# Routed-expert phase: pacing of the row scatters, row loads issued one tile earlier, and the tile loop on the tensor engine rotated with a single weight wait per tile

A Trainium2 kernel in raw Bass, reviewed for correctness before it was run.

## The reference

~~~python
import numpy as np
import jax
import jax.numpy as jnp
def _softmax(x, axis=-1):
    return jax.nn.softmax(x, axis=axis)
def _gelu(x):
    return jax.nn.gelu(x, approximate=True)
def _silu(x):
    return jax.nn.silu(x)
def _sigmoid(x):
    return jax.nn.sigmoid(x)
def _layernorm(x, axis=-1, eps=1e-05):
    m = jnp.mean(x, axis=axis, keepdims=True)
    v = jnp.var(x, axis=axis, keepdims=True)
    return (x - m) / jnp.sqrt(v + eps)
def _scatter_add(tgt, idx, src, axis=0):
    return tgt.at[idx].add(src)
def _segment_sum(src, seg, n):
    return jax.ops.segment_sum(src, seg, n)
kernel_name = 'mk_flamingo_gated_d1_seqx_r4_4d35fd'
def setup_inputs(seed: int=0):
    np.random.seed(seed)
    _w = jnp.asarray
    def _rec_inputs():
        import jax
        import jax.numpy as jnp
        _rk = jax.random.key(seed)
        x = 7.22e-05 + 1 * jax.random.normal(jax.random.fold_in(_rk, 1), (16, 128, 512), jnp.float32)
        _lenS = 128 - jax.random.randint(jax.random.fold_in(_rk, 7), (16,), 0, max(1, 128 // 4) + 1, jnp.int32)
        _lenS2 = 128 - jax.random.randint(jax.random.fold_in(_rk, 8), (16,), 0, max(1, 128 // 4) + 1, jnp.int32)
        _ctx_2048P = jax.random.normal(jax.random.fold_in(_rk, 11), (16, 16, 512), jnp.float32)
        _ctx_2048c = jax.random.dirichlet(jax.random.fold_in(_rk, 511), 0.3 * jnp.ones((16,), jnp.float32), (16, 128))
        _ctx_2048t = jnp.einsum('bsk,bkd->bsd', _ctx_2048c, _ctx_2048P)
        _ctx_2048t = _ctx_2048t * jax.lax.rsqrt(jnp.mean(jnp.square(_ctx_2048t)) + 1e-12) * 0.953939
        ctx_2048 = 4.13588e-05 + 0.999923 * (_ctx_2048t + 0.3 * jax.random.normal(jax.random.fold_in(_rk, 611), (16, 128, 512), jnp.float32))
        _g = jax.random.normal(jax.random.fold_in(_rk, 9001), (2, 1), jnp.float32)
        _g = jnp.sign(_g) * jnp.maximum(jnp.abs(_g), 1.0) + (_g == 0) * 1.0
        g_xattn = _g[0]
        g_ffn = _g[1]
        return (x, ctx_2048, g_xattn, g_ffn)
    x, ctx_2048, g_xattn, g_ffn = _rec_inputs()
    def _L0_xattn_setup():
        import jax, jax.numpy as jnp
        import numpy as np
        N_HEAD = 8
        key = jax.random.key(seed)
        k1, k2, k3 = jax.random.split(key, 3)
        b, d, m = (4, 256, 512)
        c, n = (256, 512)
        q = jax.random.normal(k1, (b, d, m), dtype=jnp.float32)
        k = jax.random.normal(k2, (d // d * b, d, n), dtype=jnp.float32).reshape(b, d, n)
        v = jax.random.normal(k3, (b, c, n), dtype=jnp.float32)
        return {'q': q, 'k': k, 'v': v}
    _L0_xattn_all = _L0_xattn_setup()
    _L0_xattn_in = {k: v for k, v in _L0_xattn_all.items() if k in ()}
    del _L0_xattn_all
    def _L0_ffn_setup():
        import jax, jax.numpy as jnp
        import numpy as np
        B, S, H = (2, 256, 512)
        E, F = (16, 256)
        TOP_K = 4
        SH_F = 1408
        key = jax.random.key(seed)
        ks = jax.random.split(key, 9)
        sc = 0.02
        return {'hidden_states': jax.random.normal(ks[0], (B, S, H), dtype=jnp.float32), 'w_router': jax.random.normal(ks[1], (H, E), dtype=jnp.float32) * sc, 'w_gate': jax.random.normal(ks[2], (E, H, F), dtype=jnp.float32) * sc, 'w_up': jax.random.normal(ks[3], (E, H, F), dtype=jnp.float32) * sc, 'w_down': jax.random.normal(ks[4], (E, F, H), dtype=jnp.float32) * sc, 'w_sh_gate': jax.random.normal(ks[5], (H, SH_F), dtype=jnp.float32) * sc, 'w_sh_up': jax.random.normal(ks[6], (H, SH_F), dtype=jnp.float32) * sc, 'w_sh_down': jax.random.normal(ks[7], (SH_F, H), dtype=jnp.float32) * sc, 'w_sh_expert_gate': jax.random.normal(ks[8], (H, 1), dtype=jnp.float32) * sc}
    _L0_ffn_all = _L0_ffn_setup()
    _L0_ffn_in = {k: v for k, v in _L0_ffn_all.items() if k in ('w_router', 'w_gate', 'w_up', 'w_down', 'w_sh_gate', 'w_sh_up', 'w_sh_down', 'w_sh_expert_gate')}
    del _L0_ffn_all
    return {'x': x, 'ctx_2048': ctx_2048, 'g_xattn': g_xattn, 'g_ffn': g_ffn, 'L0_ffn_w_router': _L0_ffn_in['w_router'], 'L0_ffn_w_gate': _L0_ffn_in['w_gate'], 'L0_ffn_w_up': _L0_ffn_in['w_up'], 'L0_ffn_w_down': _L0_ffn_in['w_down'], 'L0_ffn_w_sh_gate': _L0_ffn_in['w_sh_gate'], 'L0_ffn_w_sh_up': _L0_ffn_in['w_sh_up'], 'L0_ffn_w_sh_down': _L0_ffn_in['w_sh_down'], 'L0_ffn_w_sh_expert_gate': _L0_ffn_in['w_sh_expert_gate']}
def reference(x, ctx_2048, g_xattn, g_ffn, L0_ffn_w_router, L0_ffn_w_gate, L0_ffn_w_up, L0_ffn_w_down, L0_ffn_w_sh_gate, L0_ffn_w_sh_up, L0_ffn_w_sh_down, L0_ffn_w_sh_expert_gate):
    import jax
    import jax.numpy as jnp
    def _L0_xattn_ref(q, k, v):
        import jax, jax.numpy as jnp
        import numpy as np
        N_HEAD = 8
        b, d, m = q.shape
        c = v.shape[1]
        h = N_HEAD
        qh = q.reshape(b * h, d // h, m)
        kh = k.reshape(b * h, d // h, -1)
        vh = v.reshape(b * h, c // h, -1)
        scale = 1.0 / jnp.sqrt(jnp.asarray(d // h, dtype=q.dtype))
        qk = jnp.einsum('bdm,bdn->bmn', qh, kh) * scale
        sm = jax.nn.softmax(qk, axis=-1)
        ret = jnp.einsum('bmn,bcn->bcm', sm, vh)
        return ret.reshape(b, c, m)
    def _L0_ffn_ref(hidden_states, w_router, w_gate, w_up, w_down, w_sh_gate, w_sh_up, w_sh_down, w_sh_expert_gate):
        import jax, jax.numpy as jnp
        import numpy as np
        B, S, H = (2, 256, 512)
        E, F = (16, 256)
        TOP_K = 4
        SH_F = 1408
        b, s, h = hidden_states.shape
        x = hidden_states.reshape(-1, h)
        router_logits = x @ w_router
        probs = jax.nn.softmax(router_logits, axis=-1)
        topk_w, topk_ids = jax.lax.top_k(probs, TOP_K)
        topk_w = topk_w / jnp.sum(topk_w, axis=-1, keepdims=True)
        combine = jnp.sum(jax.nn.one_hot(topk_ids, E, dtype=x.dtype) * topk_w[..., None], axis=1)
        g = jnp.einsum('th,ehf->tef', x, w_gate)
        u = jnp.einsum('th,ehf->tef', x, w_up)
        act = jax.nn.silu(g) * u
        act = act * combine[:, :, None]
        moe_out = jnp.einsum('tef,efh->th', act, w_down)
        sg = jax.nn.silu(x @ w_sh_gate) * (x @ w_sh_up)
        shared = sg @ w_sh_down
        gate = jax.nn.sigmoid(x @ w_sh_expert_gate)
        out = moe_out + gate * shared
        return out.reshape(b, s, h)
    x = x + jnp.tanh(g_xattn[0]) * _L0_xattn_ref(_layernorm(x, axis=-1), ctx_2048, ctx_2048)
    x = x + jnp.tanh(g_ffn[0]) * _L0_ffn_ref(_layernorm(x, axis=-1), L0_ffn_w_router, L0_ffn_w_gate, L0_ffn_w_up, L0_ffn_w_down, L0_ffn_w_sh_gate, L0_ffn_w_sh_up, L0_ffn_w_sh_down, L0_ffn_w_sh_expert_gate)
    return x
_drawn_inputs = setup_inputs
def setup_inputs(seed=0):
    import zlib
    import numpy as np
    out = dict(_drawn_inputs(seed))
    spreads = {}
    factors = {'L0_ffn_w_router': 4.691,
     'L0_ffn_w_gate': 4.178,
     'L0_ffn_w_up': 4.091,
     'L0_ffn_w_down': 4.087,
     'L0_ffn_w_sh_expert_gate': 8.0}
    for name, (base, spread) in spreads.items():
        noise = np.random.default_rng([zlib.crc32(name.encode()), seed]).standard_normal(out[name].shape)
        drawn = base * np.exp(spread * noise) if base else spread * noise
        out[name] = jnp.asarray(drawn.astype(out[name].dtype))
    for name, factor in factors.items():
        out[name] = (out[name] * factor).astype(out[name].dtype)
    return out
~~~

## The kernel before

This version passed the check below.

Parts that the change does not touch are left out, as marked.

~~~python
from contextlib import ExitStack
import concourse.bass as bass
from concourse import mybir
F32 = mybir.dt.float32
F32R = mybir.dt.float32r
U32 = mybir.dt.uint32
I32 = mybir.dt.int32
ALU = mybir.AluOpType
ACT = mybir.ActivationFunctionType
AX_X = mybir.AxisListType.X
P = 128
class Group:
    def __init__(self, q, r):
        self.q, self.r, self.g = q, r, 4 * r + q
    def known(self):
        return isinstance(self.r, int)
    def at_least(self, n):
        return not self.known() or self.g >= n
    def before(self, n):
        return not self.known() or self.g < n
class Chunk:
    BEFORE_EXPERTS = 4
# ... lines 23 to 35 left out
    def last_tile(self):
        return self.tile(self.ex.NT - 1, self.tiles - 1)
# ... lines 38 to 40 left out
class Experts:
    TERMS = ((0, 0), (1, 0), (0, 1))
    PIECE = 1024
# ... lines 44 to 85 left out
def gated_block(nc, x, ctx_in, g_xattn, g_ffn, w_router, w_gate, w_up, w_down, ws_gate, ws_up, ws_down, w_eg, out):
    B, TOK, D = x.shape
    NE, _, FE = w_gate.shape
    FS = ws_gate.shape[1]
    HEADS = 8
    HD = TOK // HEADS
    HG = 4
    GR = HG * HD
    NG = B * HEADS // HG
    KC = D // P
    SCALE = float(HD) ** -0.5
    EPS = 1e-5
    PAD = 96
    TOP = 4
    NCOL = NE + 1
    assert TOK == P and D == 512 and KC == 4 and HG * 32 == P and NG == 32 and FE == 256 and TOP == KC
    with ExitStack() as whole:
        def sem(name):
            return whole.enter_context(nc.semaphore(name))
        def held(stack, name, shape, dt=F32):
            return stack.enter_context(nc.sbuf_tensor(name, shape, dt))
# ... lines 107 to 117 left out
        score_ps = whole.enter_context(nc.psum_tensor("score_ps", [P, 2, 2, D], F32))
# ... lines 119 to 121 left out
        ps = lambda name, shape, dt=F32: attn.enter_context(nc.psum_tensor(name, shape, dt))
# ... lines 123 to 161 left out
        halves = {n: nc.dram_tensor(f"{n}_dram", (B, HEADS, HD, D), F32, kind="Internal").ap()
                  for n in ("q_hi", "q_lo", "k_hi", "k_lo")}
        yn_dram = nc.dram_tensor("yn_dram", (B, TOK, D), F32, kind="Internal").ap()
# ... lines 165 to 215 left out
        def _(sp):
            def load_rows(b, j, waits):
                if waits:
                    sp.wait_ge(xn_done, b - 1)
# ... lines 220 to 255 left out
            def keep_y(b, j):
                sp.wait_ge(yn_done, b + 1)
                sp.dma_start(y_all[:, bass.ds(b * D, D)], x_res[j][:, :]).then_inc(y_kept[j], 16)
                sp.dma_start(yn_dram[b], yn[:, :]).then_inc(yn_stored, 16)
            def slot(s):
# ... lines 261 to 287 left out
        def _(pool):
# ... lines 289 to 294 left out
            def prepare(b, j, n):
# ... lines 296 to 301 left out
                pool.tensor_scalar(flat(xn[j]), x_in[j], mean_var[j][:, 0:1], rstd[j][:, 0:1],
                                   ALU.subtract, ALU.mult).then_inc(xn_done, 1)
                lower_queries(b, j)
            def lower_queries(b, j):
# ... lines 306 to 341 left out
            for i in range(3):
                pool.wait_ge(ex.w_hi_done, i + 1)
                pool.tensor_tensor(first_chunk.piece(ex.half(0, 1), i), first_chunk.piece(w_raw, i),
                                   first_chunk.piece(ex.half(0, 0), i).bitcast(F32), ALU.subtract).then_inc(ex.w_lo_done, 1)
            reciprocal_deviation(B - 1)
            split_yn(B - 1)
# ... lines 348 to 404 left out
        def _(dve):
# ... lines 406 to 408 left out
            def first_variance(b, j):
                dve.bn_aggr(mean_var[j][:, :], bn[:, j, :]).then_inc(mv_done, 1)
                dve.wait_ge(mv_done, b + 1)
                dve.tensor_scalar(var_eps[j][:, :], mean_var[j][:, 1:2], EPS, None, ALU.add).then_inc(ve_done, 1)
            fix_rows(dve, q_stack, 1)
            for j in range(2):
# ... lines 415 to 418 left out
                dve.tensor_scalar(flat(xn[j]), x_in[j], mean_var[j][:, 0:1], rstd[j][:, 0:1],
                                  ALU.subtract, ALU.mult).then_inc(xn_done, 1)
                dve.wait_ge(q_hi_done, j + 1)
                dve.tensor_tensor(q_lo[j], xn[j][:, :, :], q_hi[j].bitcast(F32), ALU.subtract).then_inc(q_lo_done, 1)
# ... lines 423 to 445 left out
            def normalise(q, g, b):
# ... lines 447 to 453 left out
                dve.tensor_tensor(dst, view[:, :, :, 0:HD], recip[:, :, :, :].to_broadcast([P, KC, HG, HD]),
                                  ALU.mult).then_inc(norm_done, 1)
            def residual(b, j, n):
                dve.wait_ge(back_done, b + 1)
                dve.wait_ge(res_loaded[j], 16 * n + 16)
                dve.scalar_tensor_tensor(out=x_res[j][:, :], in0=m_ps[:, :], scalar=tanh_g[:, 0:1], in1=x_res[j][:, :],
                                         op0=ALU.mult, op1=ALU.add).then_inc(y_done, 1)
                dve.wait_ge(y_done, b + 1)
                dve.bn_stats(bn2[:, :], x_res[j][:, :]).then_inc(bn2_done, 1)
            def variance(b):
                dve.bn_aggr(mean_var2[:, :], bn2[:, :]).then_inc(mv2_done, 1)
                dve.wait_ge(mv2_done, b + 1)
                dve.tensor_scalar(var_eps2[:, :], mean_var2[:, 1:2], EPS, None, ALU.add).then_inc(ve2_done, 1)
            def normed(b, j):
                dve.wait_ge(rstd2_done, b + 1)
# ... lines 469 to 471 left out
                dve.tensor_scalar(yn[:, :], x_res[j][:, :], mean_var2[:, 0:1], rstd2[:, 0:1],
                                  ALU.subtract, ALU.mult).then_inc(yn_done, 1)
            def upper_half(b):
                dve.wait_ge(yn32_done, b + 1)
                dve.tensor_scalar(yn_t[:, 0, :, bass.ds(b * TOK, TOK)], yn32[:, :, :], 1.0, None, ALU.mult).then_inc(ynhi_done, 1)
            def batch_of_previous(s):
                return 2 * s.r + (s.q + 1) // 2 - 1
# ... lines 479 to 530 left out
        def _(pe):
# ... lines 532 to 583 left out
            ORDER = (("TSTSTSTSV", "TSTSOTSTSV", "TSTSMTSTSV", "TSTSBTSTSV"),
                     ("TSTSSSTTV", "TSTSOTSTSVN", "TSTSMTSTSV", "TSTSSSTTV"))
            def slot(s):
                q, g, r = s.q, s.g, s.r
                q1, q2 = (q + 1) % 4, (q + 2) % 4
                for c in range(KC):
                    j = n = 0
                    for step in ORDER[q % 2][c]:
# ... lines 592 to 614 left out
                        elif step == "M" and s.before(NG - 1):
                            if has_late(s):
                                pe.wait_ge(yn32_done, batch_late(s) + 1)
                            elif s.at_least(1):
                                pe.wait_ge(norm_done, g)
                            else:
                                pe.wait_ge(vt_done, 1)
                            values_and_maxima(q1, g + 1, 2 * r + (q + 1) // 2)
# ... lines 623 to 636 left out
            by_values(3, NG - 1, KC - 1)
            pe.wait_ge(ex.w_lo_done, 1)
            pe.wait_ge(ynlo_done, 8)
            pe.wait_ge(max_done, 8 * NG)
            ex.first_products(pe, first_chunk, 0, 0, 0)
            pe.wait_ge(yn32_done, B - 1)
            outputs_t(NG - 1)
            pe.wait_ge(ex.w_lo_done, 2)
            ex.first_products(pe, first_chunk, 0, 0, 1)
            pe.wait_ge(norm_done, NG)
# ... lines 647 to 653 left out
def experts(nc, whole, sem, ex, y_all, yn_dram, ident, w_r, tanh_g, out):
    B, TOK, D = out.shape
    NE, FE, KC, SPAN, NT, HALF = ex.NE, ex.FE, ex.KC, ex.SPAN, ex.NT, ex.HALF
    TT = SPAN // TOK
    TOP = 4
    NCOL = NE + 1
    NSH = ex.FS // FE
    NTILE = B * TOP + NE - 1
    ROWS = NTILE * P
    FIRST = Chunk.BEFORE_EXPERTS
    BUFFER = 6 * ex.PIECE
    assert HALF == P and NSH == 5 and FE == 2 * P and NT == 4 and TT == 4 and TOK == P and B == NE
    stack = whole.enter_context(ExitStack())
    def held(at, name, shape, dt=F32):
        return at.enter_context(nc.sbuf_tensor(name, shape, dt))
    sb = lambda name, shape, dt=F32: held(stack, name, shape, dt)
    ps = lambda name, shape, dt=F32: stack.enter_context(nc.psum_tensor(name, shape, dt))
    w_raw, w_split, g_ps, u_ps = ex.w_raw, ex.w_split, ex.g_ps, ex.u_ps
    RING = 10
    with ExitStack() as place:
        hit = held(place, "hit", [P, TOP, NE * B])
        part = held(place, "part", [P, TOP, NE * B])
        logits_t = held(place, "logits_t", [P, SPAN])
        logits = held(place, "logits", [P, B, NCOL])
        ids = held(place, "ids", [P, NE, B])
        bound = held(place, "bound", [P, NE, 16])
        restart = held(place, "restart", [P, NE * B])
        before = held(place, "before", [P, P])
        ones = held(place, "ones", [P, P])
        upto = held(place, "upto", [P, NE * B])
    with ExitStack() as place:
        ring = [held(place, f"ring{i}", [P, D]) for i in range(RING)]
    with ExitStack() as place:
        stage = [held(place, f"stage{i}", [P, D]) for i in range(4)]
        x_split = [held(place, f"x_split{i}", [P, 2, KC, P], F32R) for i in range(2)]
# ... lines 689 to 693 left out
    hid = [sb(f"hid{i}", [P, SPAN]) for i in range(2)]
    w_top = sb("w_top", [P, B, TOP])
    pos = sb("pos", [P, TOP * B], U32)
    tables = sb("tables", [1, 2 * P], I32)
    ends = sb("ends", [P, NE], I32)
    col = sb("col", [P, B])
    th_gate = sb("th_gate", [P, B])
    top_v = sb("top_v", [P, B, 8])
    top_i = sb("top_i", [P, B, 8], U32)
    top_f = sb("top_f", [P, B, TOP])
    less = sb("less", [P, B, TOP])
    e_top = sb("e_top", [P, B, TOP])
    e_sum = sb("e_sum", [P, B, 1])
    e_rec = sb("e_rec", [P, B, 1])
    few = [sb(f"few{i}", [P, NE]) for i in range(4)]
    sign = sb("sign", [P, NE])
    number = sb("number", [P, 1])
    row2 = sb("row2", [P, 2])
    zero = sb("zero", [P, D])
    d_ps = [ps(f"d_ps{i}", [P, D]) for i in range(4)]
    xs_dram = nc.dram_tensor("xs_dram", (ROWS, D), F32, kind="Internal").ap()
    res_dram = nc.dram_tensor("res_dram", (ROWS, D), F32, kind="Internal").ap()
    w_loaded, w_fetched, w_hi_done, w_lo_done, g_done, u_done = ex.w_loaded, ex.w_fetched, ex.w_hi_done, ex.w_lo_done, ex.g_done, ex.u_done
    s_const, s_route, s_routed, s_etop, s_thg = (sem(n) for n in ("s_fconst", "s_route", "s_routed", "s_etop", "s_thg"))
    th_done, gated_done, hid_done, h_hi_done, h_lo_done = (sem(n) for n in ("th_done", "gated_done", "hid_done", "h_hi_done", "h_lo_done"))
# ... lines 719 to 723 left out
    staged = [sem(f"staged{i}") for i in range(4)]
    scattered = [sem(f"scattered{i}") for i in range(4)]
    x_loaded = [sem(f"xs_loaded{i}") for i in range(2)]
    res_stored = [sem(f"res_stored{i}") for i in range(2)]
    xt_done, xhi_done, xlo_done = sem("xt_done"), sem("xhi_done"), sem("xlo_done")
    gu_done, eth_done, egated_done, ehid_done = sem("gu_done"), sem("eth_done"), sem("egated_done"), sem("ehid_done")
    ht_done, hthi_done, htlo_done = sem("ht_done"), sem("hthi_done"), sem("htlo_done")
# ... lines 731 to 734 left out
    shared = [Chunk(n, ex) for n in range(1 + NSH)]
    early, late = shared[:FIRST], shared[FIRST:]
    ADDED = (1, 2, 2, 2, 2, 2, 2, 3)
    TILES_A = early[-1].last_tile() + 1
    UNITS_A = NT * FIRST
# ... lines 740 to 742 left out
    def tiles_in_turn(eng, one):
        for i in range(2):
            one(i, i)
        with eng.Fori(1, (NTILE - 3) // 2) as r:
            for j in range(2):
                one(2 * r + j, j)
        for i in range(NTILE - 3, NTILE):
            one(i, i % 2)
    def first_two(i):
        return isinstance(i, int) and i < 2
    def ahead(i):
        return not isinstance(i, int) or i + 2 < NTILE
    block = whole.enter_context(nc.Block())
    @block.sync
    def _(sp):
        sp.wait_ge(w_lo_done, 3 * early[1].order)
        ex.load_chunk(sp, early[1], w_loaded)
        sp.wait_ge(s_zero, 1)
        sp.dma_start(xs_dram.rearrange("(p r) d -> p r d", p=P),
                     zero[:, :].rearrange("p (o d) -> p o d", o=1).to_broadcast([P, NTILE, D])).then_inc(cleared, 16)
        sp.wait_ge(w_lo_done, 3 * early[2].order)
        ex.load_chunk(sp, early[2], w_loaded)
        sp.wait_ge(w_lo_done, 3 * early[3].order)
        ex.load_chunk(sp, early[3], w_loaded)
        sp.wait_ge(pos_done, 1)
        for b in range(B):
            if b >= 4:
                sp.wait_ge(scattered[b % 4], 64 * (b // 4))
            sp.dma_start(stage[b % 4][:, :], yn_dram[b]).then_inc(staged[b % 4], 16)
        for j in range(4):
            sp.wait_ge(scattered[j], 64 * (B // 4))
        def load_rows(i, j):
            sp.dma_start(x_rows[j][:, :], xs_dram[bass.ds(i * P, P), :]).then_inc(x_loaded[j], 16)
        def store_rows(i, j):
            sp.wait_ge(res_done, i + 1)
            sp.dma_start(res_dram[bass.ds(i * P, P), :], res[j][:, :]).then_inc(res_stored[j], 16)
        def tile(i, j):
            if ahead(i):
                sp.wait_ge(xt_done, i + 1)
                load_rows(i + 2, j)
            if not (isinstance(i, int) and i == 0):
                store_rows(i - 1, 1 - j)
        for i in range(2):
            load_rows(i, i)
        tiles_in_turn(sp, tile)
        store_rows(NTILE - 1, (NTILE - 1) % 2)
        rows = out.rearrange("b p d -> p b d")
        for t in range(NT - 1):
            sp.wait_ge(acc_done, 4 * (NT * NSH + t) + 4)
            sp.dma_start(rows[:, t * TT:(t + 1) * TT, :],
                         y_all[:, t * TT * D:(t + 1) * TT * D].rearrange("p (b d) -> p b d", b=TT)).then_inc(out_stored, 16)
        for b in range(B - TT, B):
            sp.wait_ge(acc_done, NT * NT * NSH + b + 1)
            sp.dma_start(out[b], y_all[:, b * D:(b + 1) * D]).then_inc(out_stored, 16)
        sp.wait_ge(out_stored, 16 * (NT - 1 + TT))
    @block.gpsimd
    def _(pool):
        def split(order):
            if order < FIRST:
                pool.wait_ge(w_loaded, 48 * order + 48)
            else:
                pool.wait_ge(w_fetched, 48 * (order - FIRST) + 48)
            for i in range(3):
                raw = w_raw[:, i * ex.PIECE:(i + 1) * ex.PIECE]
                hi, lo = (ex.half(order % 2, a)[:, i * ex.PIECE:(i + 1) * ex.PIECE] for a in range(2))
                pool.tensor_copy(hi, raw).then_inc(w_hi_done, 1)
                pool.wait_ge(w_hi_done, 3 * order + i + 1)
                pool.tensor_tensor(lo, raw, hi.bitcast(F32), ALU.subtract).then_inc(w_lo_done, 1)
        def load(order):
            pool.wait_ge(w_lo_done, 3 * order)
            if order < FIRST + NE:
                ex.load_expert(pool, order - FIRST, w_fetched)
            else:
                ex.load_chunk(pool, late[order - FIRST - NE], w_fetched)
        def scatter(b):
            pool.wait_ge(staged[b % 4], 16 * (b // 4) + 16)
            for k in range(TOP):
                n = k * B + b
                pool.indirect_dma_start(out=xs_dram[:, :], out_offset=bass.IndirectOffsetOnAxis(ap=pos[:, n:n + 1], axis=0),
                                        in_=stage[b % 4][:, :], in_offset=None,
                                        bounds_check=ROWS - 1).then_inc(scattered[b % 4], 16)
        def gather(b):
            for k in range(TOP):
                n, i = k * B + b, (4 * b + k) % RING
                if 4 * b + k >= RING:
                    pool.wait_ge(added, 4 * b + k - RING + 1)
                pool.indirect_dma_start(out=ring[i][:, :], out_offset=None, in_=res_dram[:, :],
                                        in_offset=bass.IndirectOffsetOnAxis(ap=pos[:, n:n + 1], axis=0),
                                        bounds_check=ROWS - 1).then_inc(gathered[i], 16)
        pool.memset(zero[:, :], 0.0).then_inc(s_zero, 1)
        pool.iota(ids[:, :, :], pattern=[[1, NE], [0, B]], base=0, channel_multiplier=0,
                  allow_small_or_imprecise_dtypes=True).then_inc(s_const, 1)
        pool.iota(bound[:, :, :], pattern=[[0, NE], [P, 16]], base=0, channel_multiplier=0,
                  allow_small_or_imprecise_dtypes=True).then_inc(s_const, 1)
        pool.iota(number[:, :], pattern=[[0, 1]], base=0, channel_multiplier=1,
                  allow_small_or_imprecise_dtypes=True).then_inc(s_const, 1)
        pool.memset(ones[:, :], 1.0).then_inc(s_const, 1)
        pool.memset(restart[:, :], 1.0).then_inc(s_const, 1)
        pool.memset(sign[:, :], 1.0).then_inc(s_const, 1)
        pool.wait_ge(s_const, 6)
        pool.memset(restart[:, :].rearrange("p (e b) -> p e b", b=B)[:, :, 0:1], 0.0).then_inc(s_const, 1)
        pool.memset(sign[:, :].rearrange("p (e o) -> p e o", o=2)[:, :, 1:2], -1.0).then_inc(s_const, 1)
        pool.memset(bound[:, :, 0:1], -1.0).then_inc(s_const, 1)
        pool.affine_select(out=before[:, :], in_=ones[:, :], compare_op=ALU.is_gt, fill=0.0,
                           base=0, pattern=[[1, P]], channel_multiplier=-1).then_inc(s_const, 1)
        def scatter_beside(n, units):
            for x in units:
                pool.wait_ge(g_done, 2 * x - 3)
                for b in range(n, n + 2):
                    scatter(b)
                n += 2
        split(1)
        pool.wait_ge(d_done, 16)
        split(2)
        pool.wait_ge(pos_done, 1)
        pool.wait_ge(cleared, 16)
        scatter_beside(0, (6, 7))
        pool.wait_ge(d_done, 16 * 2)
        split(3)
        load(4)
        scatter_beside(4, (8, 9, 10, 11))
        pool.wait_ge(d_done, 16 * 3)
        split(4)
        load(5)
        scatter_beside(12, (12, 13))
        pool.wait_ge(d_done, 16 * 4)
        split(5)
        pool.wait_ge(tables_done, 1)
        for e in range(2, NE + 1):
            load(FIRST + e)
            past = pool.value_load(ends[0:1, e - 2:e - 1], min_val=1, max_val=NTILE + 1)
            pool.wait_ge(tile_done, past)
            pool.sem_inc(w_free, 1)
            pool.wait_ge(w_free, e - 1)
            split(FIRST + e)
        load(FIRST + NE + 1)
        for j in range(2):
            pool.wait_ge(res_stored[j], 16 * ((NTILE + 1 - j) // 2))
        for b in range(4):
            gather(b)
        split(FIRST + NE + 1)
        for b in range(4, B):
            gather(b)
    @block.scalar
    def _(act):
        def hidden(c):
            for t in range(NT):
                for f in range(c.tiles):
                    y, i, x = c.tile(t, f), c.slot(t, f), c.unit(t)
                    act.wait_ge(g_done, y + 1)
                    if y >= 2:
                        act.wait_ge(hid_done, y - 1)
# ... lines 895 to 908 left out
        def upper_rows(i, j):
            act.wait_ge(xt_done, i + 1)
            if not first_two(i):
                act.wait_ge(gu_done, i - 1)
            act.activation(x_split[j][:, 0, :, :].rearrange("p k t -> p (k t)"), xt_ps[j], ACT.Copy).then_inc(xhi_done, 1)
        def result(i, j):
            act.wait_ge(tile_done, i + 2)
            if not first_two(i):
                act.wait_ge(res_stored[j], 16 * ((i - j) // 2) if isinstance(i, int) else 16 * half_of(i, j))
            act.activation(res[j][:, :], o_ps[j][:, :], ACT.Copy).then_inc(res_done, 1)
        def half_of(i, j):
            return pair[0] - (1 if j == 1 else 0)
        def tile(i, j):
            act.wait_ge(gu_done, i + 1)
            if not first_two(i):
                act.wait_ge(ehid_done, i - 1)
            act.activation(e_th[j], gu_ps[j][:, 0:FE], ACT.Tanh, scale=0.5).then_inc(eth_done, 1)
# ... lines 926 to 946 left out
        result(NTILE - 1, (NTILE - 1) % 2)
        act.wait_ge(ehid_done, NTILE)
        for c in late:
            hidden(c)
    @block.vector
    def _(dve):
# ... lines 953 to 973 left out
        def places():
# ... lines 975 to 977 left out
            dve.wait_ge(s_routed, n_steps[0])
            step(dve.tensor_copy(top_f[:, :, :], top_i[:, :, 0:TOP]))
        def weights():
            dve.wait_ge(s_etop, 1)
            step(dve.tensor_reduce(e_sum[:, :, :].rearrange("p b o -> p (b o)"), e_top[:, :, :], AX_X, ALU.add))
            step(dve.reciprocal(e_rec[:, :, :], e_sum[:, :, :]))
            step(dve.tensor_scalar(e_rec[:, :, :], e_rec[:, :, :], tanh_g[:, 1:2], None, ALU.mult))
            step(dve.tensor_tensor(w_top[:, :, :], e_top[:, :, :], e_rec[:, :, :].to_broadcast([P, B, TOP]), ALU.mult))
        def chosen():
            dve.wait_ge(s_const, 10)
            for k in range(TOP):
                across = top_f[:, :, k:k + 1].rearrange("p b o -> p o b").to_broadcast([P, NE, B])
                dve.tensor_tensor(hit[:, k, :].rearrange("p (e b) -> p e b", b=B), ids[:, :, :], across,
                                  ALU.is_equal).then_inc(s_routed, 1)
            n_steps[0] += TOP
            dve.wait_ge(s_routed, n_steps[0])
            for k in range(2):
                dve.tensor_tensor(part[:, k, :], hit[:, 2 * k, :], hit[:, 2 * k + 1, :], ALU.add).then_inc(s_routed, 1)
            n_steps[0] += 2
            dve.wait_ge(s_routed, n_steps[0])
            dve.tensor_tensor(part[:, 2, :], part[:, 0, :], part[:, 1, :], ALU.add).then_inc(mask_done, 1)
        def ranks():
            dve.wait_ge(ranked, 1)
            total, within = d_ps[3][:, 0:NE * B], d_ps[3][:, NE * B:2 * NE * B]
            step(dve.tensor_tensor_scan(upto[:, :], restart[:, :], total, 0.0, ALU.mult, ALU.add))
            step(dve.tensor_tensor(part[:, 0, :], upto[:, :], total, ALU.subtract))
            dve.tensor_tensor(part[:, 1, :], part[:, 0, :], within, ALU.add).then_inc(rank_kept, 1)
        def positions():
            dve.wait_ge(rank_kept, 1)
            count = upto[:, :].rearrange("p (e b) -> p e b", b=B)[:, :, B - 1:B]
            tiles, end, start, rows = few
            step(dve.tensor_tensor(part[:, 0, :].rearrange("p (e j) -> p e j", j=16), count.to_broadcast([P, NE, 16]),
                                   bound[:, :, :], ALU.is_gt))
            step(dve.tensor_reduce(tiles[:, :], part[:, 0, :].rearrange("p (e j) -> p e j", j=16), AX_X, ALU.add))
            step(dve.tensor_tensor_scan(end[:, :], ones[:, 0:NE], tiles[:, :], 0.0, ALU.mult, ALU.add))
            step(dve.tensor_tensor(start[:, :], end[:, :], tiles[:, :], ALU.subtract))
            step(dve.scalar_tensor_tensor(out=part[:, 2, :].rearrange("p (e b) -> p e b", b=B),
                                          in0=start[:, :].rearrange("p (e o) -> p e o", o=1).to_broadcast([P, NE, B]),
                                          scalar=float(P), in1=part[:, 1, :].rearrange("p (e b) -> p e b", b=B),
                                          op0=ALU.mult, op1=ALU.add))
            for k in range(TOP):
                dve.tensor_tensor(hit[:, k, :], hit[:, k, :], part[:, 2, :], ALU.mult).then_inc(s_routed, 1)
            n_steps[0] += TOP
            dve.wait_ge(s_routed, n_steps[0])
            step(dve.tensor_reduce(upto[:, 0:TOP * B].rearrange("p (k b) -> p k b", b=B),
                                   hit[:, :, :].rearrange("p k (e b) -> p k b e", b=B), AX_X, ALU.add))
            dve.tensor_copy(pos[:, :], upto[:, 0:TOP * B]).then_inc(pos_done, 1)
        def tile_tables():
            tiles, end, past, odd = few
            step(dve.tensor_scalar(past[:, :], end[:, :], number[:, 0:1], None, ALU.is_le))
            step(dve.tensor_tensor(odd[:, :], past[:, :], sign[:, :], ALU.mult))
            step(dve.tensor_reduce(row2[:, 0:1], past[:, 0:NE - 1], AX_X, ALU.add))
            step(dve.tensor_reduce(row2[:, 1:2], odd[:, 0:NE - 1], AX_X, ALU.add))
            step(dve.tensor_scalar(row2[:, 0:1], row2[:, 0:1], 3.0, float(3 * FIRST + 2), ALU.mult, ALU.add))
            step(dve.tensor_scalar(row2[:, 1:2], row2[:, 1:2], float(BUFFER if FIRST % 2 == 0 else -BUFFER),
                                   float(0 if FIRST % 2 == 0 else BUFFER), ALU.mult, ALU.add))
            dve.tensor_scalar(ends[:, :], end[:, :], 1.0, None, ALU.add).then_inc(row2_done, 1)
        def keep_tables():
            dve.wait_ge(row2_turned, 1)
            dve.tensor_copy(tables[0:1, :], d_ps[3][0:1, 0:2 * P]).then_inc(tables_done, 1)
        def accumulate(c, t):
            x = c.unit(t)
            for i in range(TT):
                dve.wait_ge(d_done, 4 * x + i + 1)
                if x >= 4:
                    dve.wait_ge(acc_done, 4 * x + i - 15)
                b, since = t * TT + i, x - UNITS_A
                if 0 <= since and b < sum(ADDED[:since + 1]):
                    dve.wait_ge(added, 4 * b + 4)
                y_b = y_all[:, b * D:(b + 1) * D]
                dve.scalar_tensor_tensor(out=y_b, in0=d_ps[i][:, :], scalar=col[:, b:b + 1],
                                         in1=y_b, op0=ALU.mult, op1=ALU.add).then_inc(acc_done, 1)
        def add_rows(b, x):
            dve.wait_ge(acc_done, 4 * x)
            y_b = y_all[:, b * D:(b + 1) * D]
            for k in range(TOP):
                i = (4 * b + k) % RING
                dve.wait_ge(gathered[i], 16 * ((4 * b + k) // RING) + 16)
                if k:
                    dve.wait_ge(added, 4 * b + k)
                dve.scalar_tensor_tensor(out=y_b, in0=ring[i][:, :], scalar=w_top[:, b, k:k + 1], in1=y_b,
                                         op0=ALU.mult, op1=ALU.add).then_inc(added, 1)
        def hidden(c, t):
            for f in range(c.tiles):
                y, i = c.tile(t, f), c.slot(t, f)
                dve.wait_ge(th_done, y + 1)
                dve.scalar_tensor_tensor(out=th[i][:, :], in0=th[i][:, :], scalar=1.0, in1=g_ps[i],
                                         op0=ALU.add, op1=ALU.mult).then_inc(gated_done, 1)
                dve.wait_ge(gated_done, y + 1)
                dve.wait_ge(u_done, y + 1)
                if y >= 2:
                    dve.wait_ge(h_hi_done, y - 1)
                dve.scalar_tensor_tensor(out=hid[i][:, :], in0=th[i][:, :], scalar=0.5, in1=u_ps[i],
                                         op0=ALU.mult, op1=ALU.mult).then_inc(hid_done, 1)
        def lower_hidden(c, t):
            for f in range(c.tiles):
                y, i = c.tile(t, f), c.slot(t, f)
# ... lines 1075 to 1077 left out
        def routing(n, t):
# ... lines 1079 to 1082 left out
            elif (n, t) == (0, 3):
                weights()
                chosen()
            elif (n, t) == (1, 1):
# ... lines 1087 to 1112 left out
        def tile(i, j):
            dve.wait_ge(eth_done, i + 1)
            dve.scalar_tensor_tensor(out=e_th[j], in0=e_th[j], scalar=1.0, in1=gu_ps[j][:, 0:FE],
                                     op0=ALU.add, op1=ALU.mult).then_inc(egated_done, 1)
            dve.wait_ge(egated_done, i + 1)
            if not first_two(i):
                dve.wait_ge(ht_done, i - 1)
            dve.scalar_tensor_tensor(out=e_hid[j], in0=e_th[j], scalar=0.5, in1=gu_ps[j][:, FE:2 * FE],
                                     op0=ALU.mult, op1=ALU.mult).then_inc(ehid_done, 1)
            if ahead(i):
                lower_rows(i + 2, j)
# ... lines 1124 to 1136 left out
    def _(pe):
        def first_products(c, t, f):
            y = c.tile(t, f)
            if t == 0 and f == 0:
                pe.wait_ge(w_lo_done, 3 * c.order + 2)
            if y >= 2:
                pe.wait_ge(hid_done, y - 1)
# ... lines 1144 to 1165 left out
        def turn_row2():
            pe.wait_ge(row2_done, 1)
            pe.wait_ge(acc_done, 4 * shared[1].unit(3))
            for i in range(2):
                mm = pe.matmul(d_ps[3][0:1, i * P:(i + 1) * P], row2[:, i:i + 1], ident[:, :], start=True, stop=True)
            mm.then_inc(row2_turned, 1)
        def down(c, t):
            x = c.unit(t)
            if t == 0:
                pe.wait_ge(w_lo_done, 3 * c.order + 3)
            pe.wait_ge(h_lo_done, c.tile(t, c.tiles - 1) + 1)
            for i in range(TT):
# ... lines 1178 to 1185 left out
                if c is late[0] and t == 0:
                    pe.wait_ge(res_done, NTILE)
                    pe.wait_ge(htlo_done, NTILE)
                n = 0
                for f in range(c.tiles):
# ... lines 1191 to 1196 left out
        def chunk(c, before):
            for t in range(NT):
                for f in range(c.tiles):
                    if not (c.n == 0 and t < 2) and not (c is late[0] and t == 0 and f == 0):
                        first_products(c, t, f)
                    if c.n == 1 and t == 1 and f == 0:
                        rank()
                    if c.n == 2 and t == 0 and f == 0:
                        turn_row2()
                if t:
                    down(c, t - 1)
                elif before:
                    down(before, NT - 1)
        def turn_rows(i, j):
            pe.wait_ge(x_loaded[j], 16 * (i // 2) + 16 if isinstance(i, int) else 16 * pair[0] + 32)
            if first_two(i):
                pe.wait_ge(hid_done, TILES_A)
            else:
                pe.wait_ge(xlo_done, i - 1)
            for k in range(KC):
                mm = pe.transpose(xt_ps[j][:, k * P:(k + 1) * P], x_rows[j][:, k * P:(k + 1) * P], ident[:, :])
            mm.then_inc(xt_done, 1)
        def up(i, j):
            need = pe.value_load(tables[0:1, bass.ds(i, 1)], min_val=3 * FIRST + 2, max_val=3 * (FIRST + NE))
            at = pe.value_load(tables[0:1, bass.ds(i + P, 1)], min_val=0, max_val=BUFFER)
            pe.wait_ge(w_lo_done, need)
            pe.wait_ge(xlo_done, i + 1)
            if not first_two(i):
                pe.wait_ge(ehid_done, i - 1)
            n = 0
            for k in range(KC):
                for a, b in ex.TERMS:
                    mm = pe.matmul(gu_ps[j], x_split[j][:, b, k, :], w_split[:, bass.ds(at + (a * 3 * ex.PIECE + k * 2 * FE), 2 * FE)],
                                   start=(n == 0), stop=(n == 3 * KC - 1))
                    n += 1
            mm.then_inc(gu_done, 1)
        def turn_hidden(i, j):
            pe.wait_ge(ehid_done, i + 1)
            if first_two(i):
                pe.wait_ge(acc_done, 4 * UNITS_A)
            else:
                pe.wait_ge(htlo_done, i - 1)
            for f in range(2):
                mm = pe.transpose(ht_ps[j][:, f * P:(f + 1) * P], e_hid[j][:, f * P:(f + 1) * P], ident[:, :])
            mm.then_inc(ht_done, 1)
        def down_rows(i, j):
            need = pe.value_load(tables[0:1, bass.ds(i, 1)], min_val=3 * FIRST + 2, max_val=3 * (FIRST + NE))
            at = pe.value_load(tables[0:1, bass.ds(i + P, 1)], min_val=0, max_val=BUFFER)
            pe.wait_ge(w_lo_done, need + 1)
            pe.wait_ge(htlo_done, i + 1)
            if not first_two(i):
                pe.wait_ge(res_done, i - 1)
            n = 0
            for f in range(2):
                for a, b in ex.TERMS:
                    mm = pe.matmul(o_ps[j][:, :], h_rows[j][:, a, f, :], w_split[:, bass.ds(at + (b * 3 * ex.PIECE + 2 * ex.PIECE + f * D), D)],
                                   start=(n == 0), stop=(n == 5))
                    n += 1
            mm.then_inc(tile_done, 1)
        pair = [None]
        def tile(i, j):
            up(i, j)
            if not (isinstance(i, int) and i == 0):
                down_rows(i - 1, 1 - j)
            if ahead(i):
                turn_rows(i + 2, j)
            turn_hidden(i, j)
        router()
        for n, c in enumerate(early):
            chunk(c, early[n - 1] if n else None)
        for i in range(2):
            turn_rows(i, i)
        down(early[-1], NT - 1)
        pe.wait_ge(tables_done, 1)
        pe.sem_inc(tile_done, 1)
        for i in range(2):
            tile(i, i)
        with pe.Fori(1, (NTILE - 3) // 2) as r:
            for j in range(2):
                pair[0] = r
                tile(2 * r + j, j)
        for i in range(NTILE - 3, NTILE):
            tile(i, i % 2)
        pe.wait_ge(ehid_done, NTILE)
        pe.wait_ge(xlo_done, NTILE)
        first_products(late[0], 0, 0)
        down_rows(NTILE - 1, (NTILE - 1) % 2)
        for n, c in enumerate(late):
            chunk(c, late[n - 1] if n else None)
        down(late[-1], NT - 1)
_INS = ['x', 'ctx_2048', 'g_xattn', 'g_ffn', 'L0_ffn_w_router', 'L0_ffn_w_gate', 'L0_ffn_w_up', 'L0_ffn_w_down',
        'L0_ffn_w_sh_gate', 'L0_ffn_w_sh_up', 'L0_ffn_w_sh_down', 'L0_ffn_w_sh_expert_gate']
def kernel(**inputs):
# ... lines 1290 to 1295 left out
    for name in _INS:
        a = _np.ascontiguousarray(inputs[name])
        arrays[f"in_{name}_dram"] = a
        args.append(nc.dram_tensor(f"in_{name}_dram", a.shape, _mybir.dt.from_np(a.dtype), kind="ExternalInput").ap())
    shape = tuple(inputs['x'].shape)
    args.append(nc.dram_tensor("out_0_dram", shape, _mybir.dt.float32, kind="ExternalOutput").ap())
    gated_block(nc, *args)
    r = _run(nc, [arrays], core_ids=[0])
    return r.results[0]["out_0_dram"]
~~~

## The change

The change shortens the routed-expert phase. The row scatters no longer wait for `g_done`, unit by unit of the shared chunks: the queue keeps at most `UNDER_WAY = 3` scatters in flight by waiting for the one issued three before. The sync engine loads rows three tiles ahead, as soon as the transposes have freed the buffer. The tensor engine reads the next tile's table entries before its transposes, and one wait for all three weight pieces in `up` replaces separate waits in `up` and `down_rows`.

~~~diff
--- before.py
+++ after.py
@@ -669,8 +669,9 @@
     sb = lambda name, shape, dt=F32: held(stack, name, shape, dt)
     ps = lambda name, shape, dt=F32: stack.enter_context(nc.psum_tensor(name, shape, dt))
     w_raw, w_split, g_ps, u_ps = ex.w_raw, ex.w_split, ex.g_ps, ex.u_ps
     RING = 10
+    UNDER_WAY = 3
     with ExitStack() as place:
         hit = held(place, "hit", [P, TOP, NE * B])
         part = held(place, "part", [P, TOP, NE * B])
         logits_t = held(place, "logits_t", [P, SPAN])
@@ -776,15 +777,17 @@
         def store_rows(i, j):
             sp.wait_ge(res_done, i + 1)
             sp.dma_start(res_dram[bass.ds(i * P, P), :], res[j][:, :]).then_inc(res_stored[j], 16)
         def tile(i, j):
-            if ahead(i):
-                sp.wait_ge(xt_done, i + 1)
-                load_rows(i + 2, j)
+            if not isinstance(i, int) or i + 3 < NTILE:
+                sp.wait_ge(xt_done, i + 2)
+                load_rows(i + 3, 1 - j)
             if not (isinstance(i, int) and i == 0):
                 store_rows(i - 1, 1 - j)
         for i in range(2):
             load_rows(i, i)
+        sp.wait_ge(xt_done, 1)
+        load_rows(2, 0)
         tiles_in_turn(sp, tile)
         store_rows(NTILE - 1, (NTILE - 1) % 2)
         rows = out.rearrange("b p d -> p b d")
         for t in range(NT - 1):
@@ -816,9 +819,11 @@
                 ex.load_chunk(pool, late[order - FIRST - NE], w_fetched)
         def scatter(b):
             pool.wait_ge(staged[b % 4], 16 * (b // 4) + 16)
             for k in range(TOP):
-                n = k * B + b
+                n, m = k * B + b, TOP * b + k - UNDER_WAY
+                if m >= 0:
+                    pool.wait_ge(scattered[m // TOP % 4], 64 * (m // (4 * TOP)) + 16 * (m % TOP) + 16)
                 pool.indirect_dma_start(out=xs_dram[:, :], out_offset=bass.IndirectOffsetOnAxis(ap=pos[:, n:n + 1], axis=0),
                                         in_=stage[b % 4][:, :], in_offset=None,
                                         bounds_check=ROWS - 1).then_inc(scattered[b % 4], 16)
         def gather(b):
@@ -844,28 +849,25 @@
         pool.memset(sign[:, :].rearrange("p (e o) -> p e o", o=2)[:, :, 1:2], -1.0).then_inc(s_const, 1)
         pool.memset(bound[:, :, 0:1], -1.0).then_inc(s_const, 1)
         pool.affine_select(out=before[:, :], in_=ones[:, :], compare_op=ALU.is_gt, fill=0.0,
                            base=0, pattern=[[1, P]], channel_multiplier=-1).then_inc(s_const, 1)
-        def scatter_beside(n, units):
-            for x in units:
-                pool.wait_ge(g_done, 2 * x - 3)
-                for b in range(n, n + 2):
-                    scatter(b)
-                n += 2
         split(1)
         pool.wait_ge(d_done, 16)
         split(2)
         pool.wait_ge(pos_done, 1)
         pool.wait_ge(cleared, 16)
-        scatter_beside(0, (6, 7))
+        for b in range(0, 6):
+            scatter(b)
         pool.wait_ge(d_done, 16 * 2)
         split(3)
         load(4)
-        scatter_beside(4, (8, 9, 10, 11))
+        for b in range(6, 12):
+            scatter(b)
         pool.wait_ge(d_done, 16 * 3)
         split(4)
         load(5)
-        scatter_beside(12, (12, 13))
+        for b in range(12, 16):
+            scatter(b)
         pool.wait_ge(d_done, 16 * 4)
         split(5)
         pool.wait_ge(tables_done, 1)
         for e in range(2, NE + 1):
@@ -1027,9 +1029,9 @@
             step(dve.tensor_scalar(past[:, :], end[:, :], number[:, 0:1], None, ALU.is_le))
             step(dve.tensor_tensor(odd[:, :], past[:, :], sign[:, :], ALU.mult))
             step(dve.tensor_reduce(row2[:, 0:1], past[:, 0:NE - 1], AX_X, ALU.add))
             step(dve.tensor_reduce(row2[:, 1:2], odd[:, 0:NE - 1], AX_X, ALU.add))
-            step(dve.tensor_scalar(row2[:, 0:1], row2[:, 0:1], 3.0, float(3 * FIRST + 2), ALU.mult, ALU.add))
+            step(dve.tensor_scalar(row2[:, 0:1], row2[:, 0:1], 3.0, float(3 * FIRST + 3), ALU.mult, ALU.add))
             step(dve.tensor_scalar(row2[:, 1:2], row2[:, 1:2], float(BUFFER if FIRST % 2 == 0 else -BUFFER),
                                    float(0 if FIRST % 2 == 0 else BUFFER), ALU.mult, ALU.add))
             dve.tensor_scalar(ends[:, :], end[:, :], 1.0, None, ALU.add).then_inc(row2_done, 1)
         def keep_tables():
@@ -1215,11 +1217,14 @@
                 pe.wait_ge(xlo_done, i - 1)
             for k in range(KC):
                 mm = pe.transpose(xt_ps[j][:, k * P:(k + 1) * P], x_rows[j][:, k * P:(k + 1) * P], ident[:, :])
             mm.then_inc(xt_done, 1)
-        def up(i, j):
-            need = pe.value_load(tables[0:1, bass.ds(i, 1)], min_val=3 * FIRST + 2, max_val=3 * (FIRST + NE))
+        def weights_of(i):
+            need = pe.value_load(tables[0:1, bass.ds(i, 1)], min_val=3 * FIRST + 3, max_val=3 * (FIRST + NE))
             at = pe.value_load(tables[0:1, bass.ds(i + P, 1)], min_val=0, max_val=BUFFER)
+            return need, at
+        def up(i, j, weights):
+            need, at = weights
             pe.wait_ge(w_lo_done, need)
             pe.wait_ge(xlo_done, i + 1)
             if not first_two(i):
                 pe.wait_ge(ehid_done, i - 1)
@@ -1239,11 +1244,9 @@
             for f in range(2):
                 mm = pe.transpose(ht_ps[j][:, f * P:(f + 1) * P], e_hid[j][:, f * P:(f + 1) * P], ident[:, :])
             mm.then_inc(ht_done, 1)
         def down_rows(i, j):
-            need = pe.value_load(tables[0:1, bass.ds(i, 1)], min_val=3 * FIRST + 2, max_val=3 * (FIRST + NE))
             at = pe.value_load(tables[0:1, bass.ds(i + P, 1)], min_val=0, max_val=BUFFER)
-            pe.wait_ge(w_lo_done, need + 1)
             pe.wait_ge(htlo_done, i + 1)
             if not first_two(i):
                 pe.wait_ge(res_done, i - 1)
             n = 0
@@ -1254,22 +1257,25 @@
                     n += 1
             mm.then_inc(tile_done, 1)
         pair = [None]
         def tile(i, j):
-            up(i, j)
-            if not (isinstance(i, int) and i == 0):
-                down_rows(i - 1, 1 - j)
+            last = isinstance(i, int) and i == NTILE - 1
+            following = None if last else weights_of(i + 1)
             if ahead(i):
                 turn_rows(i + 2, j)
             turn_hidden(i, j)
+            if not last:
+                up(i + 1, 1 - j, following)
+                down_rows(i, j)
         router()
         for n, c in enumerate(early):
             chunk(c, early[n - 1] if n else None)
         for i in range(2):
             turn_rows(i, i)
         down(early[-1], NT - 1)
         pe.wait_ge(tables_done, 1)
         pe.sem_inc(tile_done, 1)
+        up(0, 0, weights_of(0))
         for i in range(2):
             tile(i, i)
         with pe.Fori(1, (NTILE - 3) // 2) as r:
             for j in range(2):
~~~

## The check

The check is the build for the chip, then a run in the instruction-level simulator with its race detector on. The run must end, and the outputs must be finite and agree with the reference within bounds. The ways it can end:

A. it passes
B. a data race: two accesses to the same memory (SBUF, PSUM or DRAM) that nothing orders, a PSUM bank conflict among them
C. a semaphore race: a wait that different increments can meet, or an increment or clear that is not ordered with a wait and can change what the wait sees
D. deadlock or hang: instructions wait on each other for ever, whether the build finds the cycle, the simulator stops, or the run times out
E. NaN or inf turns up in an output or on the way
F. wrong values: finite, but they differ from the reference by more than the check allows
G. a read of memory that was never written or still holds another tile's data, or an access out of bounds
H. the build refuses the kernel: no space, an operand or instruction that the hardware rules do not allow, or a check of the builder such as low-precision accumulation
I. the chip stops the program with an error

## The review, before the run

Sizes: B = NE = 16, TOP = 4, so NTILE = 79. The loop covers tiles 2 to 75 and the tail covers 76 to 78.

**PE order: safe.** Flattened, the old order is up0, TR2, TH0, up1, DR0, TR3, TH1, up2, DR1. The new `tile` gives the same sequence, with `up(0, 0, weights_of(0))` hoisted out. At the end, tile 77 does TH77, up78, DR77, and tile 78 does TH78 only. The trailing `down_rows(NTILE - 1, ...)` is unchanged. Parities agree: `up(i + 1, 1 - j, ...)` and `down_rows(i, j)`.

**Weight wait: safe.** `need` becomes 3·e + 15, between 15 and 60, which matches the new `min_val` and the old `max_val`. `up(i)` precedes `down_rows(i)` on PE, so dropping `need + 1` loses nothing. `split` for expert e needs all tiles of expert e−2 finished. DR(i−1) precedes up(i+1), so a non-empty expert e−1 avoids a cycle. An empty expert would block, but the old order had the same property.

**Table reads: safe.** Indices stay within 79 + P, inside the 256 entries. The tables are constant after `tables_done`.

**Row loads: safe.** `load_rows(i + 3, 1 - j)` overwrites the buffer that TR(i+1) read, and `sp.wait_ge(xt_done, i + 2)` covers that read. TR(i+1) had itself waited for its load, so each `x_loaded[j]` has one DMA in flight. The loop's largest row tile is 75 + 3 = 78, and 76 + 3 is skipped. TR(i+1) precedes DR(i−1) on PE, so waiting for `xt_done` before `store_rows(i - 1)` makes no cycle.

**Removed `g_done` pacing: safe for data.** `staged`, `pos_done` and `cleared` still order each scatter's source, indices and destination. `split(3)`, `split(4)` and `split(5)` keep their `d_done` waits. SP's reload of `stage` still waits for a full 64 per batch.

**Scatter throttle: least trusted.** All four scatters of a batch increment the same semaphore, `scattered[b % 4]`. The new wait asks for `64 * (m // (4 * TOP)) + 16 * (m % TOP) + 16`, with m three scatters back.

- b=0, k=3 gives m=0 and a wait for `scattered[0]` ≥ 16. Scatters k=0, 1 and 2 have been issued on that semaphore, 48 in total, and nothing orders their completions. Any of the three can meet the wait.
- b=1, k=0 gives m=1 and a wait for ≥ 32 with 64 issued.
- b=1, k=1 gives m=2 and a wait for ≥ 48 with 64 issued.
- b=1, k=2 gives m=3 and a wait for ≥ 64 with 64 issued. This is the only exact case in four.

The page "DMA: Bandwidth & Descriptors" of the Trainium skill says that engines finish a DMA independently and that one queue does not order completions. Later DMAs sharing a semaphore can therefore fill an earlier one's count, and the page asks for one semaphore per in-flight slot.

The rest of the visible code avoids such waits. `x_loaded`, `res_stored`, `staged` and `gathered` are split by slot. `w_loaded` is awaited at 48, the whole chunk, although the split works piece by piece. The old `scattered` waits were all whole batches.

The data would survive, because the throttle protects no buffer and the exact batch waits on SP remain. A detector that rejects a wait which different increments can satisfy should still stop at the first throttled scatter. It passes only if the tool treats completions on the Pool queue as ordered.

**Deadlock in the scatter: none found.** Each wait names an earlier issued scatter. Pool reaches batch b+4 after issuing all of batch b, and SP then reloads the stage.

**Numerics:** the matmul terms and their order are unchanged.

Chances: A 23, B 3, C 65, D 4, E 1, F 1, G 1, H 1, I 1.

Forecast: C

## The result

The version failed with a semaphore race.

~~~text
SemaphoreRace: Pool (I-4598) waits for semaphore $198 scattered0 >= 16, which can be met by Pool (I-4589) (incremented it to 16) and also by Pool (I-4595) (incremented it to 48): on hardware the wait may pass after either.
~~~

## The repair

A later version passed the same check. Against the failing version:

~~~diff
--- before.py
+++ after.py
@@ -717,19 +717,19 @@
     w_loaded, w_fetched, w_hi_done, w_lo_done, g_done, u_done = ex.w_loaded, ex.w_fetched, ex.w_hi_done, ex.w_lo_done, ex.g_done, ex.u_done
     s_const, s_route, s_routed, s_etop, s_thg = (sem(n) for n in ("s_fconst", "s_route", "s_routed", "s_etop", "s_thg"))
     th_done, gated_done, hid_done, h_hi_done, h_lo_done = (sem(n) for n in ("th_done", "gated_done", "hid_done", "h_hi_done", "h_lo_done"))
     d_done, acc_done = sem("d_done"), sem("acc_done")
     router_done, logits_t_done, turned, logits_done = sem("router_done"), sem("logits_t_done"), sem("turned"), sem("logits_done")
     mask_done, ranked, rank_kept, pos_done = sem("mask_done"), sem("ranked"), sem("rank_kept"), sem("pos_done")
     row2_done, row2_turned, tables_done = sem("row2_done"), sem("row2_turned"), sem("tables_done")
     s_zero, cleared = sem("s_zero"), sem("cleared")
     staged = [sem(f"staged{i}") for i in range(4)]
-    scattered = [sem(f"scattered{i}") for i in range(4)]
+    scattered = [sem(f"scattered{i}") for i in range(UNDER_WAY)]
     x_loaded = [sem(f"xs_loaded{i}") for i in range(2)]
     res_stored = [sem(f"res_stored{i}") for i in range(2)]
     xt_done, xhi_done, xlo_done = sem("xt_done"), sem("xhi_done"), sem("xlo_done")
     gu_done, eth_done, egated_done, ehid_done = sem("gu_done"), sem("eth_done"), sem("egated_done"), sem("ehid_done")
     ht_done, hthi_done, htlo_done = sem("ht_done"), sem("hthi_done"), sem("htlo_done")
     tile_done, res_done, w_free = sem("tile_done"), sem("res_done"), sem("w_free")
     gathered = [sem(f"gathered{i}") for i in range(RING)]
     added = sem("added")
     out_stored = sem("out_stored")
@@ -760,24 +760,26 @@
         ex.load_chunk(sp, early[1], w_loaded)
         sp.wait_ge(s_zero, 1)
         sp.dma_start(xs_dram.rearrange("(p r) d -> p r d", p=P),
                      zero[:, :].rearrange("p (o d) -> p o d", o=1).to_broadcast([P, NTILE, D])).then_inc(cleared, 16)
         sp.wait_ge(w_lo_done, 3 * early[2].order)
         ex.load_chunk(sp, early[2], w_loaded)
         sp.wait_ge(w_lo_done, 3 * early[3].order)
         ex.load_chunk(sp, early[3], w_loaded)
         sp.wait_ge(pos_done, 1)
+        def all_landed(b):
+            for m in range(TOP * b + TOP - UNDER_WAY, TOP * b + TOP):
+                sp.wait_ge(scattered[m % UNDER_WAY], 16 * (m // UNDER_WAY) + 16)
         for b in range(B):
             if b >= 4:
-                sp.wait_ge(scattered[b % 4], 64 * (b // 4))
+                all_landed(b - 4)
             sp.dma_start(stage[b % 4][:, :], yn_dram[b]).then_inc(staged[b % 4], 16)
-        for j in range(4):
-            sp.wait_ge(scattered[j], 64 * (B // 4))
+        all_landed(B - 1)
         def load_rows(i, j):
             sp.dma_start(x_rows[j][:, :], xs_dram[bass.ds(i * P, P), :]).then_inc(x_loaded[j], 16)
         def store_rows(i, j):
             sp.wait_ge(res_done, i + 1)
             sp.dma_start(res_dram[bass.ds(i * P, P), :], res[j][:, :]).then_inc(res_stored[j], 16)
         def tile(i, j):
             if not isinstance(i, int) or i + 3 < NTILE:
                 sp.wait_ge(xt_done, i + 2)
                 load_rows(i + 3, 1 - j)
@@ -816,22 +818,22 @@
             if order < FIRST + NE:
                 ex.load_expert(pool, order - FIRST, w_fetched)
             else:
                 ex.load_chunk(pool, late[order - FIRST - NE], w_fetched)
         def scatter(b):
             pool.wait_ge(staged[b % 4], 16 * (b // 4) + 16)
             for k in range(TOP):
                 n, m = k * B + b, TOP * b + k - UNDER_WAY
                 if m >= 0:
-                    pool.wait_ge(scattered[m // TOP % 4], 64 * (m // (4 * TOP)) + 16 * (m % TOP) + 16)
+                    pool.wait_ge(scattered[m % UNDER_WAY], 16 * (m // UNDER_WAY) + 16)
                 pool.indirect_dma_start(out=xs_dram[:, :], out_offset=bass.IndirectOffsetOnAxis(ap=pos[:, n:n + 1], axis=0),
                                         in_=stage[b % 4][:, :], in_offset=None,
-                                        bounds_check=ROWS - 1).then_inc(scattered[b % 4], 16)
+                                        bounds_check=ROWS - 1).then_inc(scattered[m % UNDER_WAY], 16)
         def gather(b):
             for k in range(TOP):
                 n, i = k * B + b, (4 * b + k) % RING
                 if 4 * b + k >= RING:
                     pool.wait_ge(added, 4 * b + k - RING + 1)
                 pool.indirect_dma_start(out=ring[i][:, :], out_offset=None, in_=res_dram[:, :],
                                         in_offset=bass.IndirectOffsetOnAxis(ap=pos[:, n:n + 1], axis=0),
                                         bounds_check=ROWS - 1).then_inc(gathered[i], 16)
         pool.memset(zero[:, :], 0.0).then_inc(s_zero, 1)
~~~

## Which parts matter

Each of these was run through the same check:

- only the part of the repair at lines 726 to 726 (from `scattered = [sem(f"scattered{i}") for i in range(4)]`) of the failing version: was refused by the build ("IndexError: list index out of range /   line 1308, in kernel: gated_block(nc, *args) /   line 653, in gated_block: experts(nc, whole, sem, ex, y_all, yn_dram, ident, w_r, tanh_g, out)")
- only the part of the repair at lines 769 to 774 (from `for b in range(B):`) of the failing version: failed with a semaphore race, as before
- only the part of the repair at lines 825 to 828 (from `pool.wait_ge(scattered[m // TOP % 4], 64 * (m // (4 * TOP)) + 16 * (m `) of the failing version: deadlocked ("DeadlockException: Deadlock detected! / simulate(): machine quiescent with 10 timeline(s) still parked — deadlock: /   core 0 I-4444: parked on SemWait { wait: SyncWait { sync_type: semaphore, id: 201, ant_name: Some("scattered3"), wait_mode: sem_ge_imm, wait_value: Some(64), wait_reg: None }, receive_overhead_ns: 0 }")
- the repair without its part at lines 726 to 726 (from `scattered = [sem(f"scattered{i}") for i in range(4)]`) of the failing version: passed the check
- the repair without its part at lines 769 to 774 (from `for b in range(B):`) of the failing version: was refused by the build ("IndexError: list index out of range /   line 1308, in kernel: gated_block(nc, *args) /   line 653, in gated_block: experts(nc, whole, sem, ex, y_all, yn_dram, ident, w_r, tanh_g, out)")
- the repair without its part at lines 825 to 828 (from `pool.wait_ge(scattered[m // TOP % 4], 64 * (m // (4 * TOP)) + 16 * (m `) of the failing version: was refused by the build ("IndexError: list index out of range /   line 653, in gated_block: experts(nc, whole, sem, ex, y_all, yn_dram, ident, w_r, tanh_g, out) /   line 803, in experts: @block.gpsimd")

## Why

The fault is the new throttle in `scatter(b)`. It waits with `pool.wait_ge(scattered[m // TOP % 4], 64 * (m // (4 * TOP)) + 16 * (m % TOP) + 16)`, while all four scatters of a batch still end in `.then_inc(scattered[b % 4], 16)`. Up to four unordered DMAs therefore feed one semaphore, and three waits in every four ask for an intermediate count.

The message can be placed by counting. Pool waits for `scattered0 >= 16` only when m = 0. That is `TOP * b + k` = 3, so b = 0 and k = 3. By then the scatters k = 0, 1 and 2 have been issued on `scattered[0]`, bringing it to 16, 32 and 48. Nothing orders their completions. The tool names the increment to 16 and the increment to 48, and either can let the wait pass. The waits at b = 1, k = 0 (32 of 64 issued) and k = 1 (48 of 64) have the same fault. At k = 2 the wait asks for all 64 and is exact.

The repair at lines 825 to 828 removes it. Scatter number s = m + 3 increments `scattered[m % UNDER_WAY]`, which is slot s % 3, also when m is negative. The wait for scatter m then asks for `16 * (m // UNDER_WAY) + 16`. That is everything issued on that semaphore so far, because the next scatter on it comes after the wait. One scatter per semaphore is in flight, so this is a cure and not only a quieter check.

Lines 769 to 774 do not touch the race: alone, they left it as before. They are needed because the counts now mean something else to SP. With lines 825 to 828 alone the run deadlocked on `scattered3` at 64. In SP's code that wait stands before the stage load of batch 7 (b % 4 = 3, 64 · 1). Pool's increments reach only slots 0, 1 and 2, so no instruction shown raises `scattered3`, and SP waits for ever. Pool's `scatter(7)` begins by waiting for that stage load.

`all_landed(b)` names only the last three scatters of a batch. The first is covered because the fourth was issued after a wait for it.

Line 726 is tidying: without it the repair passed. Alone, or combined with only one of the other two parts, it gave an IndexError, since old lines still index slot 3.

The rotated tile loop, the row loads three tiles ahead, the single weight wait and the removed `g_done` pacing stand unchanged in the passing version, so they have no part in this failure.

The evidence does not settle whether three scatters in flight is a limit that anything needs.

## On a chip

By the code, no wrong data would follow: the throttle guards no buffer, and SP still waits for whole batches of 64 before it reuses `stage` or reads `xs_dram`. The throttle itself could fail, since the Trainium skill's page "DMA: Bandwidth & Descriptors" says each engine posts its own increment and a later DMA can fill an earlier one's count; by count, up to six scatters could be under way instead of three. Nothing shown says whether six would do harm.

## The review in hindsight

The review was right in letter and in place. The deciding step was to write the throttle out with numbers: "b=0, k=3 gives m=0 and a wait for `scattered[0]` ≥ 16. Scatters k=0, 1 and 2 have been issued on that semaphore, 48 in total, and nothing orders their completions." The tool stopped at exactly that wait and quoted 16 and 48.

Comparing with the rest of the kernel also helped. `gathered`, `x_loaded` and `staged` are split by slot, and the old `scattered` waits were for whole batches, so the new wait was the odd one out.

It also separated the two questions correctly: the data is protected by SP's exact waits, and the fault lies only in what the wait can mean. No run contradicts its findings on the tile loop, the row loads or the weight wait, which the passing version keeps. No real flaw shows.

## What to carry to other kernels

When a change adds a wait for one particular DMA, count everything that may have been issued on its semaphore at that moment. If the awaited value is below that total, another DMA's increments can meet the wait, unless that other DMA was itself issued only after the awaited one was known to have landed. To keep N DMAs in flight, give each of the N slots its own semaphore and, before issuing the next DMA on a slot, wait for all that has been issued on it. When the slots are renumbered, convert every other waiter on those semaphores too, or one may wait on a semaphore that nothing raises any more.
